# A change to a kernel

A Trainium2 kernel in Tile for eight cores. Each change is traced through the code before it is run; then its result is given, and at the end why.

## The inputs

From the reference program:

~~~python
kernel_name = 'mk_prb_d1_jaxref_r4_87a0d9'
~~~

The reference program's inputs, by name, type and shape, before any split over the cores:

~~~text
L0_attn_x: bfloat16 [2, 2048, 256]
L0_attn_Wq: bfloat16 [256, 256]
L0_attn_bq: bfloat16 [256]
L0_attn_Wk: bfloat16 [256, 256]
L0_attn_bk: bfloat16 [256]
L0_attn_Wv: bfloat16 [256, 256]
L0_attn_bv: bfloat16 [256]
L0_attn_Wo: bfloat16 [256, 256]
L0_attn_bo: bfloat16 [256]
L0_attn_relative_k: bfloat16 [511, 16]
L0_attn_relative_v: bfloat16 [511, 16]
L0_ffn_router_w: bfloat16 [8, 256]
L0_ffn_gate_w: bfloat16 [8, 256, 512]
L0_ffn_gate_b: bfloat16 [8, 512]
L0_ffn_up_w: bfloat16 [8, 256, 512]
L0_ffn_up_b: bfloat16 [8, 512]
L0_ffn_down_w: bfloat16 [8, 512, 256]
L0_ffn_down_b: bfloat16 [8, 256]
~~~

## The kernel

This version passes the check below. Parts that the changes do not touch are left out, as marked.

~~~python
import numpy as np
import concourse.bass as bass
from concourse import mybir
BF = mybir.dt.bfloat16
F32 = mybir.dt.float32
I32 = mybir.dt.int32
ALU = mybir.AluOpType
ACT = mybir.ActivationFunctionType
AX = mybir.AxisListType
ENG = mybir.EngineType
NB = 16
NCH = 8
UMIN = -796
TW = 1308
WMIN = -831
A1W = 768
NW1 = 448
NW2 = 708
EXT = 1535
SUM_LO, SUM_HI = 1e-25, 1e25
def input_shard_spec():
    return {"L0_attn_x": ("core_a", None, None)}
def band_kind(c, rb):
    lo, hi = 256 * c, 256 * c + 255
    if rb * 128 - hi > 255:
        return 1
    if rb * 128 + 127 - lo < -766:
        return -1
    return 0
def consts():
    parts = []
    parts.append(np.eye(128))
# ... lines 33 to 35 left out
    parts.append(bc)
# ... lines 37 to 39 left out
    parts.append(s.reshape(128, 64))
# ... lines 41 to 46 left out
    mk = np.zeros((128, 3, 2))
    for q in range(128):
        k, h2 = q % 32, (q // 32) % 2
        for kind in range(3):
            if k < 16 or (kind == 0 and k == 16) or (kind == 2 and k == 18):
                mk[q, kind, h2] = 1.0
    parts.append(mk.reshape(128, 6))
# ... lines 54 to 58 left out
    parts.append(m32)
# ... lines 60 to 62 left out
    parts.append(m8)
    parts.append(np.ones((128, 1)))
# ... lines 65 to 68 left out
    parts.append(er.reshape(128, 8))
    return np.concatenate(parts, axis=1).astype(np.float32)
def kernel(tc, ins, outs):
    nc = tc.nc
    out = outs[0]
    x = ins["L0_attn_x"]
    q64 = (nc.sync.partition_id() % 4) * 64
    relk = ins["L0_attn_relative_k"]
    relv = ins["L0_attn_relative_v"]
    CT = nc.inline_tensor(consts(), name="consts_tab")
    per_cm = tc.sbuf_pool(name="per", bufs=1)
    per = per_cm.__enter__()
    work_cm = tc.sbuf_pool(name="work", bufs=2)
    work = work_cm.__enter__()
    dram_cm = tc.tile_pool(name="dram", bufs=1, space=bass.MemoryType.DRAM)
# ... lines 84 to 89 stand in the diff
    ps_s = ps_s_cm.__enter__()
    ps_v_cm = tc.psum_pool(name="ps_v", bufs=1)
    ps_v = ps_v_cm.__enter__()
    ps_m_cm = tc.psum_pool(name="ps_m", bufs=1)
    ps_m = ps_m_cm.__enter__()
    xo = per.tile([128, 4, 256], BF, name="xo")
    for ch in range(2):
        src = x[0].rearrange("(t c r) d -> c r t d", t=4, c=2, r=256)[ch]
        nc.sync.dma_start(out=xo[64 * ch:64 * ch + 64], in_=src[bass.ds(q64, 64)])
    cf = per.tile([128, 353], F32, name="cf")
    nc.scalar.dma_start(out=cf[:], in_=CT[:, :])
    wsb = {}
    for nme in ("Wq", "Wk", "Wv", "Wo"):
        wsb[nme] = pro.tile([128, 2, 256], BF, name="w_" + nme)
    xb = pro.tile([128, NB, 256], BF, name="xb")
# ... lines 105 to 115 left out
    for a, t in ((0, 0), (1, 510)):
        nc.scalar.dma_start(out=rel8[:, a], in_=relk[t:t + 1].to_broadcast([8, 16]))
# ... lines 118 to 126 left out
    gub = pro.tile([32, 2, 128], BF, name="gub")
    nc.sync.dma_start(out=gub[:, 0], in_=ins["L0_ffn_gate_b"].rearrange("e (f p) -> (e f) p", p=128))
    nc.sync.dma_start(out=gub[:, 1], in_=ins["L0_ffn_up_b"].rearrange("e (f p) -> (e f) p", p=128))
    rk_sb = pro.tile([128, 4, 16], BF, name="rk_sb")
    nc.sync.dma_start(out=rk_sb[:, 0:3], in_=relk[0:384].rearrange("(t p) k -> p t k", p=128))
    nc.sync.dma_start(out=rk_sb[0:127, 3], in_=relk[384:511])
    bv3 = pro.tile([128, 256], BF, name="bv3")
    nc.sync.dma_start(out=bv3[:], in_=ins["L0_attn_bv"][:].unsqueeze(0).to_broadcast([128, 256]))
    rv2 = pro.tile([128, 2, 16], BF, name="rv2")
    for a, t in ((0, 0), (1, 510)):
        nc.sync.dma_start(out=rv2[:, a], in_=relv[t:t + 1].to_broadcast([128, 16]))
    experts = {}
    def load_expert(e):
        gw = wpool.tile([128, 2, 512], BF, name="gw")
        uw = wpool.tile([128, 2, 512], BF, name="uw")
        dw = wpool.tile([128, 4, 256], BF, name="dw")
        nc.sync.dma_start(out=gw[:], in_=ins["L0_ffn_gate_w"][e].rearrange("(k p) f -> p k f", p=128))
        nc.sync.dma_start(out=uw[:], in_=ins["L0_ffn_up_w"][e].rearrange("(k p) f -> p k f", p=128))
        nc.sync.dma_start(out=dw[:], in_=ins["L0_ffn_down_w"][e].rearrange("(k p) f -> p k f", p=128))
        experts[e] = (gw, uw, dw)
    load_expert(0)
    ext_v = dram.tile([EXT, 16], BF, name="ext_v")
    nc.sync.dma_start(out=ext_v[0:257], in_=relv[0:1].to_broadcast([257, 16]))
# ... lines 150 to 155 stand in the diff
    nc.sync.dma_start(out=dbo[0:8], in_=ins["L0_ffn_down_b"][:, :])
    nc.sync.dma_start(out=dbo[8:9], in_=ins["L0_attn_bo"][:].unsqueeze(0))
    rw = pro.tile([8, 256], BF, name="rw")
    nc.sync.dma_start(out=rw[:], in_=ins["L0_ffn_router_w"][:, :])
    cb = per.tile([128, 353], BF, name="cb")
    nc.vector.tensor_copy(cb[:], cf[:])
    identf = cf[:, 0:128]
    ident = cb[:, 0:128]
    bcb = cb[:, 128:256]
    ssel = cb[:, 256:320].rearrange("p (j m) -> p j m", j=2)
    mr = cb[:, 320:324]
    mq = cb[:, 324:328]
    mkf = cf[:, 328:334].rearrange("p (k h) -> p k h", k=3)
    m32 = cf[:, 334:336]
    m8 = cf[:, 336:344]
    onesf = cf[:, 344:345]
    E = per.tile([128, 8, 128], BF, name="E")
    nc.gpsimd.tensor_copy(E[:], cf[:, 345:353].unsqueeze(2).to_broadcast([128, 8, 128]))
    eps = per.tile([128, 1], F32, name="eps")
    nc.vector.memset(eps[:], -0.5)
    def ln_stats(src, n):
        mv = pro.tile([128, n, 2], F32, name="mv%d" % n, bufs=3)
        for j in range(n):
            st = pro.tile([128, 6], F32, name="bnst", bufs=4)
            nc.vector.bn_stats(st[:], src[:, j])
            nc.vector.bn_aggr(mv[:, j], st[:])
        ve = pro.tile([128, n], F32, name="ve%d" % n, bufs=3)
        nc.vector.tensor_scalar_add(ve[:], mv[:, :, 1], 1e-5)
        rs = pro.tile([128, n], F32, name="rs%d" % n, bufs=3)
        nc.gpsimd.tensor_tensor(rs[:], ve[:], eps[:].to_broadcast([128, n]), op=ALU.pow)
        nm = pro.tile([128, n], F32, name="nm%d" % n, bufs=3)
        nc.vector.scalar_tensor_tensor(nm[:], mv[:, :, 0], -1.0, rs[:], ALU.mult, ALU.mult)
        return mv, rs, nm
    rot = [0]
    def misc(shape, dt=F32):
        return ps_m.tile(shape, dt, name="m")
    def psum(shape, dt=F32):
        rot[0] += 1
        k = rot[0] % 4
        return misc(shape, dt) if k == 3 else ps_v.tile(shape, dt, name=("av", "ar0", "ar1")[k])
    mvo, rso, nmo = ln_stats(xo, 4)
    xn_o = pro.tile([128, 4, 256], BF, name="xn_o")
    for t in range(4):
        nc.vector.tensor_scalar(xn_o[:, t], xo[:, t], mvo[:, t, 0:1], rso[:, t:t + 1], ALU.subtract, ALU.mult)
    xnT = per.tile([128, 2, 512], BF, name="xnT")
    pt = psum([128, 2, 512], BF)
    for kt in range(2):
        for t in range(4):
            nc.tensor.transpose(pt[:, kt, 128 * t:128 * t + 128], xn_o[:, t, 128 * kt:128 * kt + 128], ident)
    nc.scalar.copy(xnT[:], pt[:])
    def wT(nme):
        pt = psum([128, 2, 256], BF)
        for o in range(2):
            for kt in range(2):
                nc.tensor.transpose(pt[:, kt, 128 * o:128 * o + 128], wsb[nme][:, o, 128 * kt:128 * kt + 128], ident)
        return pt
    rp = pro.tile([2, 8, 16], BF, name="rp")
    nc.vector.tensor_copy(rp[:], rel2[:].unsqueeze(1).to_broadcast([2, 8, 16]))
# ... lines 214 to 216 left out
    nc.vector.tensor_tensor(bqr[:], bqp[:].unsqueeze(2).to_broadcast([8, 2, 2, 16]), rel8[:].unsqueeze(1).to_broadcast([8, 2, 2, 16]), op=ALU.mult)
    bqs = pro.tile([8, 2, 2], F32, name="bqs")
    nc.vector.reduce_sum(bqs[:], bqr[:], axis=AX.X)
# ... lines 220 to 229 left out
    nc.vector.tensor_tensor(bqr4[:], bq44[:].unsqueeze(2).to_broadcast([4, 4, 2, 16]), rel8[0:4].unsqueeze(1).to_broadcast([4, 4, 2, 16]), op=ALU.mult)
    bqs4 = pro.tile([4, 4, 2], F32, name="bqs4")
    nc.vector.reduce_sum(bqs4[:], bqr4[:], axis=AX.X)
    nc.vector.tensor_copy(bqf[:, :, 16:20:2], bqs4[:])
    bq4 = pro.tile([16, 8, 16], F32, name="bq4")
    nc.vector.tensor_copy(bq4[:], bq16[:].unsqueeze(1).to_broadcast([16, 8, 16]))
    ptf = psum([128, 32])
    nc.tensor.transpose(ptf[:, 0:8], bqd[:].rearrange("t a h k -> t (a h k)"), identf[0:8, 0:8])
    nc.tensor.transpose(ptf[:, 8:12], bkd[:].rearrange("t h k -> t (h k)"), identf[0:4, 0:4])
    nc.tensor.transpose(ptf[:, 12:16], bqf[:].rearrange("t h k -> t (h k)"), identf[0:4, 0:4])
    nc.tensor.transpose(ptf[:, 16:32], bq4[:].rearrange("h r k -> h (r k)"), identf[0:16, 0:16])
    ptb = psum([128, 2], BF)
    nc.tensor.transpose(ptb[:], rp[:].rearrange("t h k -> t (h k)"), ident[0:2, 0:2])
    bias = per.tile([128, 32], F32, name="bias")
    nc.vector.tensor_copy(bias[:], ptf[:])
    kbias = per.tile([128, 4], F32, name="kbias")
    nc.vector.tensor_scalar_mul(kbias[:], bias[:, 8:12], 0.25)
    rcol = pro.tile([128, 2], F32, name="rcol")
    nc.vector.tensor_copy(rcol[:], ptb[:])
    Rsel = pro.tile([128, 8, 2], BF, name="Rsel")
    nc.vector.tensor_tensor(Rsel[:], m8.unsqueeze(2).to_broadcast([128, 8, 2]), rcol[:].unsqueeze(1).to_broadcast([128, 8, 2]), op=ALU.mult)
    bm = pro.tile([128, 2, 8], F32, name="bm")
# ... lines 252 to 258 stand in the diff
    pt = wT("Wq")
    v = pt[:].rearrange("p a (h k) -> p (a h) k", h=16)
    nc.vector.tensor_copy(wqP[:].rearrange("p a h k -> p (a h) k")[:, :, 0:16], v)
    nc.scalar.copy(wqR[:].rearrange("p a h r k -> p (a h) r k"), v.unsqueeze(2).to_broadcast([128, 32, 2, 16]))
    pr = psum([128, 2, 16, 2])
    for kt in range(2):
        for o in range(2):
            nc.tensor.matmul(pr[:, kt, 8 * o:8 * o + 8], wsb["Wq"][:, o, 128 * kt:128 * kt + 128], Rsel[:], start=True, stop=True)
    nc.vector.tensor_copy(wqP[:].rearrange("p a h k -> p (a h) k")[:, :, 16:20:2], pr[:].rearrange("p a h v -> p (a h) v"))
    pt = wT("Wk")
    nc.vector.tensor_copy(wkP[:].rearrange("p a h k -> p (a h) k")[:, :, 0:16], pt[:].rearrange("p a (h k) -> p (a h) k", h=16))
    pt = wT("Wv")
    nc.scalar.copy(wvT[:], pt[:])
    Qf = per.tile([128, 2, 4, 512], BF, name="Qf")
    bmf = pro.tile([128, 2, 4], F32, name="bmf")
    nc.vector.tensor_tensor(bmf[:], bias[:, 12:16].unsqueeze(1).to_broadcast([128, 2, 4]), m32.unsqueeze(2).to_broadcast([128, 2, 4]), op=ALU.mult)
    for hb in range(4):
        pq = psum([128, 512])
        for kt in range(2):
            nc.tensor.matmul(pq[:], wqP[:, kt, 4 * hb:4 * hb + 4].rearrange("p h k -> p (h k)"), xnT[:, kt], start=kt == 0, stop=kt == 1)
        nc.vector.tensor_scalar(Qf[:, 1, hb], pq[:], bias[:, 12 + hb:13 + hb], m32[:, 1:2], ALU.add, ALU.mult)
        nc.scalar.activation(Qf[:, 0, hb], pq[:], ACT.Identity, bias=bmf[:, 0, hb:hb + 1], scale=m32[:, 0:1])
    Kb = per.tile([128, 4, 2048], BF, name="Kb")
    Km = per.tile([128, 4, 2048], BF, name="Km")
    Vb = per.tile([128, NB, 288], BF, name="Vb")
    Vl = per.tile([128, 8, 288], BF, name="Vl")
    Vh = per.tile([128, 12, 288], BF, name="Vh")
    for vt in (Vb, Vh, Vl):
        nc.gpsimd.memset(vt[:, :, 16:272:17], 1.0)
        nc.gpsimd.memset(vt[:, :, 272:288], 1.0)
    bvl = bv3[:].rearrange("p (h k) -> p h k", h=16)
# ... lines 290 to 295 stand in the diff
        for j in range(4):
            if j % 2:
                nc.scalar.activation(xn[:, j], xb[:, 4 * g4 + j], ACT.Identity, bias=nm[:, j:j + 1], scale=rs[:, j:j + 1])
            else:
                nc.vector.tensor_scalar(xn[:, j], xb[:, 4 * g4 + j], mv[:, j, 0:1], rs[:, j:j + 1], ALU.subtract, ALU.mult)
        xbT = pro.tile([128, 2, 512], BF, name="xbT", bufs=2)
        pt = psum([128, 2, 512], BF)
        for kt in range(2):
            for j in range(4):
                nc.tensor.transpose(pt[:, kt, 128 * j:128 * j + 128], xn[:, j, 128 * kt:128 * kt + 128], ident)
        nc.vector.tensor_copy(xbT[:], pt[:])
        cs = slice(512 * g4, 512 * g4 + 512)
        for tp in range(2):
            pk = ps_s.tile([128, 2, 512], F32, name="s")
            for i in range(2):
                tt = 2 * tp + i
                for kt in range(2):
                    nc.tensor.matmul(pk[:, i], wkP[:, kt, 4 * tt:4 * tt + 4, :].rearrange("p h k -> p (h k)"), xbT[:, kt], start=kt == 0, stop=kt == 1)
                nc.scalar.activation(Kb[:, tt, cs], pk[:, i], ACT.Identity, bias=kbias[:, tt:tt + 1], scale=0.25)
        nc.sync.dma_start(out=Km[64:128, :, cs], in_=Kb[0:64, :, cs])
        nc.sync.dma_start(out=Km[0:64, :, cs], in_=Kb[64:128, :, cs])
        for jp in range(2):
            pv = psum([128, 2, 256])
            for i in range(2):
                j = 2 * jp + i
                for kt in range(2):
                    nc.tensor.matmul(pv[:, i], xbT[:, kt, 128 * j:128 * j + 128], wvT[:, kt], start=kt == 0, stop=kt == 1)
            for i in range(2):
                rb = 4 * g4 + 2 * jp + i
# ... lines 325 to 346 stand in the diff
        for kt in range(2):
            for hf in range(2):
                rhs = xnT[:, kt].rearrange("p (c f l) -> p c f l", c=8, f=2)[:, :, hf, :]
                nc.tensor.matmul(pq[64 * hf:64 * hf + 64], wqP[:, kt, 2 * p:2 * p + 2].rearrange("p h k -> p (h k)"), rhs, start=kt == 0, stop=kt == 1)
# ... lines 351 to 358 stand in the diff
                    rhs = xnT[:, kt].rearrange("p (c f g j i) -> p c f g j i", c=8, f=2, g=8, j=2)[:, :, hf, :, j, :]
                    r0 = 64 * hf + 32 * j
                    nc.tensor.matmul(pq[r0:r0 + 32], wqR[:, kt, h].rearrange("p r k -> p (r k)"), rhs, start=kt == 0, stop=kt == 1)
        for j in range(2):
# ... lines 363 to 438 stand in the diff
        if f == 0 and t0 == 0:
            hts[e] = work.tile([128, 4, 512], BF, name="hT", bufs=2)
        hT = hts[e]
        pgu = [pm([128, 512]), pm([128, 512])] if n == 512 else [pm([128, 2, 256])] * 2
        pg, pu = (pgu[0][:], pgu[1][:]) if n == 512 else (pgu[0][:, 0], pgu[0][:, 1])
        for w, po in ((gw, pg), (uw, pu)):
# ... lines 445 to 455 stand in the diff
    def ffn_down(e, tp, pm):
        dw = experts[e][2]
        hT = hts[e]
        pd = pm([128, 2, 256])
        for i in range(2):
            t = 2 * tp + i
            for f in range(4):
                nc.tensor.matmul(pd[:, i], hT[:, f, 128 * t:128 * t + 128], dw[:, f], start=f == 0, stop=f == 3)
            nc.vector.scalar_tensor_tensor(y[:, t], pd[:, i], pw[:, t, e:e + 1], y[:, t], ALU.mult, ALU.add)
    def ffn_quanta(e, pm, n):
# ... lines 466 to 485 stand in the diff
        return ks[0] if ks[0] == ks[1] else 0
    def scores_band(c, rb):
        kind = band_kind(c, rb)
        s = ps_s.tile([128, 2, 16, 32], F32, name="s")
        sf = s[:].rearrange("p f h l -> p f (h l)")
        for p in range(8):
            for hf in range(2):
                K = Kb if p % 2 == hf else Km
                nc.tensor.matmul(
                    sf[:, hf, 64 * p:64 * p + 64],
                    K[64 * hf:64 * hf + 64, p // 2, 128 * rb:128 * rb + 128],
                    Qk[64 * hf:64 * hf + 64, p, c].rearrange("p a b -> p (a b)"),
                    start=p == 0, stop=False, skip_group_check=True)
        if kind == 0:
            for g in range(8):
                u = 128 * rb - 256 * c - 4 * g - UMIN
                for hf in range(2):
                    nc.tensor.matmul(
                        s[:, hf, :, 4 * g:4 * g + 4], T[64 * hf:64 * hf + 64, u:u + 128],
                        Qb[64 * hf:64 * hf + 64, c, g].rearrange("p h i -> p (h i)"),
                        start=False, stop=g == 7, skip_group_check=True)
        else:
            a = (kind + 1) // 2
            for j in range(4):
                for hf in range(2):
                    nc.tensor.matmul(s[:, hf, j:16:4, :], E[:, 4 * a + j, :], Qf[:, a, :, 64 * c + 32 * hf:64 * c + 32 * hf + 32],
                                     start=False, stop=j == 3, skip_group_check=True)
        return s
    def scores_far(cc, rb, jp):
        a = 0 if far(cc, rb) < 0 else 1
        s = ps_s.tile([128, 2, 4, 128], F32, name="s")
        for hb in range(4):
            for j2 in range(2):
                r0 = 32 * (2 * jp + j2)
                nc.tensor.matmul(s[:, j2, hb], Kb[r0:r0 + 32, hb, 128 * rb:128 * rb + 128], Qf[r0:r0 + 32, a, hb, 128 * cc:128 * cc + 128],
                                 start=hb == 0, stop=hb == 3, skip_group_check=True, tile_position=(r0, 0))
        return s
    def flat(ap):
        return ap.rearrange("p a b c -> p (a b c)")
# ... lines 525 to 533 stand in the diff
    def order(cc):
        f = [rb for rb in range(NB) if far(cc, rb)]
        b = [rb for rb in range(NB) if not far(cc, rb)]
        if cc == 0:
            return [8, 9, 10, 11, 12, 13, 14, 15, 0, 6, 1, 7, 2, 3, 4, 5]
        o = []
        while f or b:
            if b:
                o.append(b.pop(0))
            if f and len(f) * 2 >= len(b):
                o.append(f.pop(0))
        return o
    orders = [order(cc) for cc in range(4)]
    bands = [[rb for rb in orders[c // 2] if band_kind(c, rb) == 0] for c in range(NCH)]
    def step_pv(cc, rb, P, acc):
        av, ar = acc
        f = far(cc, rb)
        for h in range(16):
            ct, hb = h % 4, h // 4
            if f:
                V, k0 = (Vl, rb) if f < 0 else (Vh, rb - 4)
                runs = [(V, k0, P[:].rearrange("p i n -> p (i n)")[:, 512 * ct + 128 * hb:512 * ct + 128 * hb + 128], 0, 128)]
            else:
                ks = [band_kind(2 * cc + i, rb) for i in range(2)]
                Pv = P[:].rearrange("p i (f h l) -> p i f h l", f=2, h=16)
                if ks[0] == ks[1]:
                    runs = [(Vb, rb, Pv.rearrange("p i f h l -> p (i f) h l")[:, :, h, :], 0, 128)]
                else:
                    runs = []
                    for i in range(2):
                        V, k0 = ((Vl, rb), (Vb, rb), (Vh, rb - 4))[ks[i] + 1]
                        runs.append((V, k0, Pv[:, i, :, h, :], 64 * i, 64))
            for V, k0, rhs, o, n in runs:
                nc.tensor.matmul(av[32 * ct:32 * ct + 32, 128 * hb + o:128 * hb + o + n], V[:, k0, 17 * h:17 * h + 32], rhs,
                                 start=rb == orders[cc][0] and hb == 0 and o == 0, stop=False, skip_group_check=True)
        for i in range(2):
            c = 2 * cc + i
            if band_kind(c, rb) == 0:
                Pv = P[:, i].rearrange("p (f h l) -> p f h l", f=2, h=16)
                for g in range(8):
                    for hf in range(2):
                        w = 128 * rb - 256 * c - 32 * hf - 4 * g - 3 - WMIN
                        At, w = (A1, w - A1W) if w >= A1W else (A2, w)
                        nc.tensor.matmul(ar[i][64 * hf:64 * hf + 64, 64 * g:64 * g + 64], At[:, 16 * w:16 * w + 64], Pv[:, hf, :, 4 * g:4 * g + 4],
                                         start=rb == bands[c][0] and g == 0, stop=rb == bands[c][-1], skip_group_check=True)
    def finish_steps(cc, acc):
        av, ar = acc
        st = {}
        o2 = work.tile([128, 2, 8, 16, 4], BF, name="o2", bufs=1)
        for i in range(2):
            nc.vector.tensor_tensor(o2[:, i].rearrange("p g h i -> p (g h) i"), ar[i][:].rearrange("p (a i) -> p a i", i=4), mr.unsqueeze(1).to_broadcast([128, 128, 4]), op=ALU.mult)
        def fin2():
            for hb in range(4):
                for hf in range(2):
                    for ct in range(4):
                        h = 4 * hb + ct
# ... lines 590 to 600 stand in the diff
            nc.tensor.matmul(pb[:], bcb, st["hl"][1][:], start=False, stop=True)
# ... lines 602 to 608 stand in the diff
            py = misc([128, 256])
            for hb in range(4):
                nc.tensor.matmul(py[:], st["at"][:, hb], woP[:, hb], start=hb == 0, stop=hb == 3)
            nc.vector.tensor_copy(yat[:, cc], py[:])
        return [fin2, fin3, fin4]
    mrow = dram.tile([NCH, 1024], BF, name="mrow")
    def redo(cc):
        mxt = late.tile([128, 2, 1024], BF, name="Pg", bufs=1)
        mx = mxt[:].rearrange("p i (f h l) -> p i f h l", f=2, h=16)
        for rb in range(NB):
            def upd(i, s):
                if far(cc, rb):
                    for j2 in range(2):
                        for k in range(2):
                            for hf in range(2):
                                d = mx[:, k, hf, 2 * i + j2:16:4, :]
                                v = s[:, j2, :, 64 * k + 32 * hf:64 * k + 32 * hf + 32]
                                if rb == 0:
                                    nc.vector.tensor_copy(d, v)
                                else:
                                    nc.vector.tensor_tensor(d, v, d, op=ALU.max)
                else:
                    d, v = flat(mx[:, i]), flat(s[:])
                    if rb == 0:
                        nc.vector.tensor_copy(d, v)
                    else:
                        nc.vector.tensor_tensor(d, v, d, op=ALU.max)
            step_scores(cc, rb, upd)
        for k in range(2):
            c = 2 * cc + k
            m8t = work.tile([128, 8], F32, name="m8t", bufs=1)
            pt = misc([128, 1024], BF)
            mf = flat(mx[:, k])
            for b in range(8):
                nc.tensor.transpose(pt[:, 128 * b:128 * b + 128], mf[:, 128 * b:128 * b + 128], ident)
            nc.vector.reduce_max(m8t[:], pt[:].rearrange("p (k r) -> p k r", k=8), axis=AX.X)
            mn = work.tile([128, 8], BF, name="mn", bufs=1)
            nc.vector.tensor_scalar_mul(mn[:], m8t[:], -1.0)
            nc.sync.dma_start(out=mrow[c].rearrange("(b p) -> p b", p=128), in_=mn[:])
            src = mrow[c:c + 1].rearrange("o (f p a l) -> o f p a l", f=2, p=8, a=2)
            for hf in range(2):
                for h2 in range(2):
                    r = 32 * (2 * hf + h2) + 17
                    if True:
                        nc.sync.dma_start(out=Qk[r:r + 1, :, c, h2, :], in_=src[:, hf, :, h2, :])
            srcf = mrow[c:c + 1].rearrange("o (f b j l) -> o f b j l", f=2, b=4, j=4)
            for j in range(4):
                for hf in range(2):
                    for a in range(2):
                        nc.sync.dma_start(out=Qf[32 * j + 17:32 * j + 18, a, :, 64 * c + 32 * hf:64 * c + 32 * hf + 32], in_=srcf[:, hf, :, j, :])
        acc = alloc_acc()
        for rb in orders[cc]:
# ... lines 661 to 698 stand in the diff
        if e >= 1 and e < 7:
            fillers += [lambda e=e, q0=qs[0]: (load_expert(e + 1), q0())] + qs[1:]
        else:
            fillers += qs
    nfill = len(fillers)
    todo = []
    pvq = []
    accs = {}
# ... lines 707 to 713 stand in the diff
            step_pv(cc, rb, P, accs[cc])
# ... lines 715 to 742 stand in the diff
~~~

## The check

Each version is built for the chip and then run in the instruction-level simulator with its race detector on. The run must end, and the outputs must be finite and agree with the reference within bounds. A version can fail by a data race, a semaphore race, a deadlock, NaN or inf, wrong values, a read of memory that it has not written, or a refusal by the build. The simulator fills memory that was never written with NaN and refuses most reads of bytes that still belong to an earlier tile. Tile gives a tile its slot at its first write; tiles of one tag take their slots in the order in which the code first writes them, while other ready work may be reordered; a deadlock over slots is found when the kernel is built. The race detector takes semaphore waits and drains, with what follows from them, as order. Queue order serves between TensorE's matmuls and transposes, except in the row-tile case below; on another engine it does not order a compute instruction's write after an earlier compute instruction's read, whatever the distance. It also counts as data races, when nothing orders them, two engines on one PSUM bank and 32-partition quadrant, reads included; two matmuls from different row tiles of one tiling mode into one bank and quadrant; and two Pool instructions in which different Q7 cores both read or both write the same 16 partitions, the cores being counted from each operand's start partition. A wait on an engine's compute instruction covers its earlier compute instructions. Most reads of SBUF or PSUM bytes last written under another tensor's name are refused, padding included.

## Change 1, to the kernel above

~~~diff
--- before.py
+++ after.py
@@ -84,6 +84,8 @@
     dram = dram_cm.__enter__()
     w_cm = tc.sbuf_pool(name="wts", bufs=2)
     wpool = w_cm.__enter__()
+    mid_cm = tc.sbuf_pool(name="mid", bufs=1)
+    mid = mid_cm.__enter__()
     pro_cm = tc.sbuf_pool(name="pro", bufs=1)
     pro = pro_cm.__enter__()
     ps_s_cm = tc.psum_pool(name="ps_s", bufs=2)
@@ -150,6 +152,13 @@
     nc.sync.dma_start(out=ext_v[257:768], in_=relv[:, :])
     nc.sync.dma_start(out=ext_v[768:1279], in_=relv[:, :])
     nc.sync.dma_start(out=ext_v[1279:1535], in_=relv[510:511].to_broadcast([256, 16]))
+    evf = ext_v[:].rearrange("a k -> (a k)")
+    def load_A(dst, w0, n):
+        base = evf[bass.ds((192 + w0 - q64) * 16, n * 16)]
+        src = bass.AP(base.tensor, base.offset, [[16, 128], [1, n * 16]], runtime_checks=base.runtime_checks, dep_tracking_offset=base.dep_tracking_offset)
+        nc.sync.dma_start(out=dst, in_=src)
+    A1 = per.tile([128, NW1 * 16], BF, name="A1")
+    load_A(A1[:], A1W, NW1)
     load_expert(1)
     load_w("Wo")
     dbo = pro.tile([9, 256], BF, name="dbo")
@@ -252,7 +261,7 @@
     nc.vector.tensor_tensor(bm[:], bias[:, 0:8].unsqueeze(1).to_broadcast([128, 2, 8]), mkf[:, 1].unsqueeze(2).to_broadcast([128, 2, 8]), op=ALU.mult)
     wqP = pro.tile([128, 2, 16, 32], BF, name="wqP")
     wkP = pro.tile([128, 2, 16, 32], BF, name="wkP")
-    wqR = pro.tile([128, 2, 16, 2, 16], BF, name="wqR")
+    wqR = mid.tile([128, 2, 16, 2, 16], BF, name="wqR")
     wvT = pro.tile([128, 2, 256], BF, name="wvT")
     nc.gpsimd.memset(wkP[:], 0.0)
     nc.gpsimd.memset(wqP[:], 0.0)
@@ -290,6 +299,29 @@
     rvb = [rv2[:, a].unsqueeze(1).to_broadcast([128, 16, 16]) for a in range(2)]
     def vview(vt, k):
         return vt[:, k, 0:272].rearrange("p (h k) -> p h k", h=16)[:, :, 0:16]
+    pt = psum([128, 64], BF)
+    for a in range(2):
+        nc.tensor.transpose(pt[:, 32 * a:32 * a + 32], gub[:, a], ident[0:32, 0:32])
+    gu = per.tile([128, 64], F32, name="gu")
+    nc.vector.tensor_copy(gu[:], pt[:])
+    gbh = per.tile([128, 32], F32, name="gbh")
+    nc.vector.tensor_scalar_mul(gbh[:], gu[:, 0:32], 0.5)
+    pt = psum([16, 512], BF)
+    for t in range(4):
+        n = 128 if t < 3 else 127
+        nc.tensor.transpose(pt[:, 128 * t:128 * t + n], rk_sb[0:n, t], ident[0:n, 0:n])
+    extT = pro.tile([16, EXT + 1], BF, name="extT")
+    nc.vector.tensor_copy(extT[:, 257:768], pt[:, 0:511])
+    nc.vector.tensor_copy(extT[:, 768:1279], pt[:, 0:511])
+    nc.vector.tensor_copy(extT[:, 0:257], pt[:, 0:1].to_broadcast([16, 257]))
+    nc.vector.tensor_copy(extT[:, 1279:1536], pt[:, 510:511].to_broadcast([16, 257]))
+    ext_k = dram.tile([16, EXT + 1], BF, name="ext_k")
+    nc.sync.dma_start(out=ext_k[:], in_=extT[:])
+    T = per.tile([128, TW], BF, name="T")
+    for hf in range(2):
+        for i in range(4):
+            r0 = 64 * hf + 16 * i
+            nc.sync.dma_start(out=T[r0:r0 + 16, :], in_=ext_k[:, bass.ds(227 - 32 * hf - i - q64, TW)])
     for g4 in G4:
         mv, rs, nm = ln_stats(xb[:, 4 * g4:4 * g4 + 4], 4)
         xn = pro.tile([128, 4, 256], BF, name="xn", bufs=2)
@@ -325,22 +357,6 @@
                 nc.vector.tensor_tensor(vview(Vb, rb), pv[:, i].rearrange("p (h k) -> p h k", h=16), bvl, op=ALU.add)
                 if rb >= 4:
                     nc.gpsimd.tensor_tensor(vview(Vh, rb - 4), vview(Vb, rb), rvb[1], op=ALU.add)
-    pt = psum([16, 512], BF)
-    for t in range(4):
-        n = 128 if t < 3 else 127
-        nc.tensor.transpose(pt[:, 128 * t:128 * t + n], rk_sb[0:n, t], ident[0:n, 0:n])
-    extT = pro.tile([16, EXT + 1], BF, name="extT")
-    nc.vector.tensor_copy(extT[:, 257:768], pt[:, 0:511])
-    nc.vector.tensor_copy(extT[:, 768:1279], pt[:, 0:511])
-    nc.vector.tensor_copy(extT[:, 0:257], pt[:, 0:1].to_broadcast([16, 257]))
-    nc.vector.tensor_copy(extT[:, 1279:1536], pt[:, 510:511].to_broadcast([16, 257]))
-    ext_k = dram.tile([16, EXT + 1], BF, name="ext_k")
-    nc.sync.dma_start(out=ext_k[:], in_=extT[:])
-    T = per.tile([128, TW], BF, name="T")
-    for hf in range(2):
-        for i in range(4):
-            r0 = 64 * hf + 16 * i
-            nc.sync.dma_start(out=T[r0:r0 + 16, :], in_=ext_k[:, bass.ds(227 - 32 * hf - i - q64, TW)])
     Qk = per.tile([128, 8, 8, 2, 32], BF, name="Qk")
     for p in range(8):
         pq = psum([128, 8, 32])
@@ -351,8 +367,8 @@
         nc.vector.tensor_scalar(Qk[:, p, :, 0, :], pq[:], bias[:, p:p + 1], mkf[:, 1, 0:1], ALU.add, ALU.mult)
         nc.scalar.activation(Qk[:, p, :, 1, :], pq[:], ACT.Identity, bias=bm[:, 1, p:p + 1], scale=mkf[:, 1, 1:2])
     Qb = per.tile([128, 8, 8, 16, 4], BF, name="Qb")
-    for h in range(16):
-        pq = psum([128, 8, 8, 2])
+    def qb_head(h):
+        pq = misc([128, 8, 8, 2])
         for kt in range(2):
             for hf in range(2):
                 for j in range(2):
@@ -363,76 +379,80 @@
             nc.vector.scalar_tensor_tensor(
                 Qb[:, :, :, h, 2 * j:2 * j + 2].rearrange("p c g i -> p (c g) i"), pq[:].rearrange("p c g i -> p (c g) i"), bias[:, 16 + h:17 + h],
                 mq[:, 2 * j:2 * j + 2].unsqueeze(1).to_broadcast([128, 64, 2]), ALU.add, ALU.mult)
-    pt = psum([128, 64], BF)
-    for a in range(2):
-        nc.tensor.transpose(pt[:, 32 * a:32 * a + 32], gub[:, a], ident[0:32, 0:32])
-    gu = per.tile([128, 64], F32, name="gu")
-    nc.vector.tensor_copy(gu[:], pt[:])
-    gbh = per.tile([128, 32], F32, name="gbh")
-    nc.vector.tensor_scalar_mul(gbh[:], gu[:, 0:32], 0.5)
-    xnf = pro.tile([128, 4, 256], F32, name="xnf")
+    pw = per.tile([128, 4, 8], F32, name="pw")
+    y = per.tile([128, 4, 256], F32, name="y")
+    xnf = mid.tile([128, 4, 256], F32, name="xnf")
     for t in range(4):
         nc.gpsimd.tensor_scalar(xnf[:, t], xo[:, t], mvo[:, t, 0:1], rso[:, t:t + 1], ALU.subtract, ALU.mult)
-    xnTf = pro.tile([128, 2, 512], F32, name="xnTf")
-    for kt in range(2):
-        pt = psum([128, 512])
+    xnTf = mid.tile([128, 2, 512], F32, name="xnTf")
+    rwf = mid.tile([8, 256], F32, name="rwf")
+    nc.vector.tensor_copy(rwf[:], rw[:])
+    dbf = mid.tile([9, 256], F32, name="dbf")
+    nc.vector.tensor_copy(dbf[:], dbo[:])
+    rwT = mid.tile([128, 2, 8], F32, name="rwT")
+    lgT = mid.tile([8, 512], F32, name="lgT")
+    pf = mid.tile([128, 4, 9], F32, name="pf")
+    nc.vector.memset(pf[:], 1.0)
+    pfT = mid.tile([9, 4, 128], F32, name="pfT")
+    def router_x(kt):
+        pt = misc([128, 512])
         for t in range(4):
             nc.tensor.transpose(pt[:, 128 * t:128 * t + 128], xnf[:, t, 128 * kt:128 * kt + 128], identf)
-        nc.scalar.copy(xnTf[:, kt], pt[:])
-    rwf = pro.tile([8, 256], F32, name="rwf")
-    nc.vector.tensor_copy(rwf[:], rw[:])
-    rwT = pro.tile([128, 2, 8], F32, name="rwT")
-    pt = psum([128, 2, 8])
-    for kt in range(2):
-        nc.tensor.transpose(pt[:, kt], rwf[:, 128 * kt:128 * kt + 128], identf[0:8, 0:8])
-    nc.vector.tensor_copy(rwT[:], pt[:])
-    pw = per.tile([128, 4, 8], F32, name="pw")
-    lg = pro.tile([128, 4, 8], F32, name="lg")
-    pt = psum([128, 4, 8])
-    for t in range(4):
+        nc.vector.tensor_copy(xnTf[:, kt], pt[:])
+    def router_w():
+        pt = misc([128, 2, 8])
         for kt in range(2):
-            nc.tensor.matmul(pt[:, t], xnTf[:, kt, 128 * t:128 * t + 128], rwT[:, kt], start=kt == 0, stop=kt == 1)
-    nc.vector.tensor_copy(lg[:], pt[:])
-    top = pro.tile([128, 4, 8], F32, name="top")
-    for t in range(4):
-        nc.vector.max(top[:, t], lg[:, t])
-    ex = pro.tile([128, 4, 8], F32, name="ex")
-    nc.vector.tensor_tensor(ex[:], lg[:], top[:, :, 0:1].to_broadcast([128, 4, 8]), op=ALU.subtract)
-    nc.scalar.activation(ex[:], ex[:], ACT.Exp)
-    mk = pro.tile([128, 4, 8], F32, name="mk")
-    nc.vector.tensor_tensor(mk[:], lg[:], top[:, :, 1:2].to_broadcast([128, 4, 8]), op=ALU.is_ge)
-    z = pro.tile([128, 4, 2], F32, name="z")
-    nc.vector.reduce_sum(z[:, :, 0:1], ex[:], axis=AX.X)
-    nc.vector.tensor_tensor(ex[:], ex[:], mk[:], op=ALU.mult)
-    nc.vector.reduce_sum(z[:, :, 1:2], ex[:], axis=AX.X)
-    den = pro.tile([128, 4, 1], F32, name="den")
-    nc.vector.scalar_tensor_tensor(den[:], z[:, :, 0:1], 1e-9, z[:, :, 1:2], ALU.mult, ALU.add)
-    nc.vector.reciprocal(den[:], den[:])
-    pf = pro.tile([128, 4, 9], F32, name="pf")
-    nc.vector.memset(pf[:], 1.0)
-    nc.vector.tensor_tensor(pf[:, :, 0:8], ex[:], den[:].to_broadcast([128, 4, 8]), op=ALU.mult)
-    nc.vector.tensor_scalar_mul(pw[:], pf[:, :, 0:8], 0.5)
-    dbf = pro.tile([9, 256], F32, name="dbf")
-    nc.vector.tensor_copy(dbf[:], dbo[:])
-    y = per.tile([128, 4, 256], F32, name="y")
-    pfT = pro.tile([9, 4, 128], F32, name="pfT")
-    pt = psum([9, 4, 128])
-    for t in range(4):
-        nc.tensor.transpose(pt[:, t], pf[:, t], identf)
-    nc.vector.tensor_copy(pfT[:], pt[:])
-    for t in range(4):
-        pt = psum([128, 256])
-        nc.tensor.matmul(pt[:], pfT[:, t], dbf[:], start=True, stop=True)
-        nc.vector.tensor_tensor(y[:, t], pt[:], xo[:, t], op=ALU.add)
-    woc = pro.tile([128, 2, 16, 32], BF, name="woc")
+            nc.tensor.transpose(pt[:, kt], rwf[:, 128 * kt:128 * kt + 128], identf[0:8, 0:8])
+        nc.vector.tensor_copy(rwT[:], pt[:])
+    def router_l():
+        pt = misc([8, 512])
+        for kt in range(2):
+            nc.tensor.matmul(pt[:], rwT[:, kt], xnTf[:, kt], start=kt == 0, stop=kt == 1)
+        nc.vector.tensor_copy(lgT[:], pt[:])
+    def router_p():
+        lg = mid.tile([128, 4, 8], F32, name="lg")
+        pt = misc([128, 4, 8])
+        for t in range(4):
+            nc.tensor.transpose(pt[:, t], lgT[:, 128 * t:128 * t + 128], identf[0:8, 0:8])
+        nc.vector.tensor_copy(lg[:], pt[:])
+        top = mid.tile([128, 4, 8], F32, name="top")
+        for t in range(4):
+            nc.vector.max(top[:, t], lg[:, t])
+        ex = mid.tile([128, 4, 8], F32, name="ex")
+        nc.vector.tensor_tensor(ex[:], lg[:], top[:, :, 0:1].to_broadcast([128, 4, 8]), op=ALU.subtract)
+        nc.scalar.activation(ex[:], ex[:], ACT.Exp)
+        mk = mid.tile([128, 4, 8], F32, name="mk")
+        nc.vector.tensor_tensor(mk[:], lg[:], top[:, :, 1:2].to_broadcast([128, 4, 8]), op=ALU.is_ge)
+        z = mid.tile([128, 4, 2], F32, name="z")
+        nc.vector.reduce_sum(z[:, :, 0:1], ex[:], axis=AX.X)
+        nc.vector.tensor_tensor(ex[:], ex[:], mk[:], op=ALU.mult)
+        nc.vector.reduce_sum(z[:, :, 1:2], ex[:], axis=AX.X)
+        den = mid.tile([128, 4, 1], F32, name="den")
+        nc.vector.scalar_tensor_tensor(den[:], z[:, :, 0:1], 1e-9, z[:, :, 1:2], ALU.mult, ALU.add)
+        nc.vector.reciprocal(den[:], den[:])
+        nc.vector.tensor_tensor(pf[:, :, 0:8], ex[:], den[:].to_broadcast([128, 4, 8]), op=ALU.mult)
+        nc.vector.tensor_scalar_mul(pw[:], pf[:, :, 0:8], 0.5)
+    def router_t():
+        pt = misc([9, 4, 128])
+        for t in range(4):
+            nc.tensor.transpose(pt[:, t], pf[:, t], identf)
+        nc.vector.tensor_copy(pfT[:], pt[:])
+    def router_y(tp):
+        pt = misc([128, 2, 256])
+        for i in range(2):
+            t = 2 * tp + i
+            nc.tensor.matmul(pt[:, i], pfT[:, t], dbf[:], start=True, stop=True)
+            nc.vector.tensor_tensor(y[:, t], pt[:, i], xo[:, t], op=ALU.add)
+    woc = mid.tile([128, 2, 16, 32], BF, name="woc")
     nc.gpsimd.memset(woc[:], 0.0)
     nc.gpsimd.tensor_copy(woc[:].rearrange("p o h k -> p (o h) k")[:, :, 0:16], wsb["Wo"][:].rearrange("p o (h k) -> p (o h) k", h=16))
     woP = per.tile([128, 4, 256], BF, name="woP")
-    pt = psum([128, 4, 256], BF)
-    for hb in range(4):
-        for o in range(2):
-            nc.tensor.transpose(pt[:, hb, 128 * o:128 * o + 128], woc[:, o, 4 * hb:4 * hb + 4, :].rearrange("p h k -> p (h k)"), ident)
-    nc.vector.tensor_copy(woP[:], pt[:])
+    def wo_t():
+        pt = misc([128, 4, 256], BF)
+        for hb in range(4):
+            for o in range(2):
+                nc.tensor.transpose(pt[:, hb, 128 * o:128 * o + 128], woc[:, o, 4 * hb:4 * hb + 4, :].rearrange("p h k -> p (h k)"), ident)
+        nc.vector.tensor_copy(woP[:], pt[:])
     hts = {}
     def ffn_up(e, f, pm, t0, n):
         gw, uw, _ = experts[e]
@@ -445,11 +465,11 @@
             for kt in range(2):
                 nc.tensor.matmul(po, w[:, kt, 128 * f:128 * f + 128], xnT[:, kt, t0:t0 + n], start=kt == 0, stop=kt == 1)
         j = 4 * e + f
-        th = work.tile([128, 512], BF, name="th")
+        th = work.tile([128, 256], BF, name="th", bufs=4)
         nc.scalar.activation(th[:, 0:n], pg, ACT.Tanh, bias=gbh[:, j:j + 1], scale=0.5)
-        ub = work.tile([128, 512], BF, name="ub")
+        ub = work.tile([128, 256], BF, name="ub", bufs=3)
         nc.vector.tensor_scalar_add(ub[:, 0:n], pu, gu[:, 32 + j:33 + j])
-        a1 = work.tile([128, 512], BF, name="a1")
+        a1 = work.tile([128, 256], BF, name="a1", bufs=4)
         nc.vector.scalar_tensor_tensor(a1[:, 0:n], pg, gu[:, j:j + 1], ub[:, 0:n], ALU.add, ALU.mult)
         nc.gpsimd.tensor_scalar_add(th[:, 0:n], th[:, 0:n], 1.0)
         nc.gpsimd.tensor_tensor(hT[:, f, t0:t0 + n], th[:, 0:n], a1[:, 0:n], op=ALU.mult)
@@ -466,20 +486,13 @@
         return [lambda f=f, t0=t0: ffn_up(e, f, pm, t0, n) for t0 in range(0, 512, n) for f in range(4)] + [lambda tp=tp: ffn_down(e, tp, pm) for tp in range(2)]
     for rb in range(8):
         nc.gpsimd.tensor_tensor(vview(Vl, rb), vview(Vb, rb), rvb[0], op=ALU.add)
-    evf = ext_v[:].rearrange("a k -> (a k)")
-    def load_A(dst, w0, n):
-        base = evf[bass.ds((192 + w0 - q64) * 16, n * 16)]
-        src = bass.AP(base.tensor, base.offset, [[16, 128], [1, n * 16]], runtime_checks=base.runtime_checks, dep_tracking_offset=base.dep_tracking_offset)
-        nc.sync.dma_start(out=dst, in_=src)
-    A1 = per.tile([128, NW1 * 16], BF, name="A1")
-    load_A(A1[:], A1W, NW1)
     pro_cm.__exit__(None, None, None)
     late_cm = tc.sbuf_pool(name="late", bufs=1, reuse_waits="tile")
     late = late_cm.__enter__()
     A2 = late.tile([128, NW2 * 16], BF, name="A2")
     load_A(A2[:], 0, NW2)
     yat = late.tile([128, 4, 256], F32, name="yat")
-    yo = late.tile([128, 4, 256], BF, name="yo")
+    yo = late.tile([128, 1026], BF, name="yo")
     rng = late.tile([128, 4, 2], F32, name="rng")
     def far(cc, rb):
         ks = [band_kind(2 * cc + a, rb) for a in range(2)]
@@ -525,9 +538,13 @@
     def step_scores(cc, rb, use):
         for i in range(2):
             use(i, scores_far(cc, rb, i) if far(cc, rb) else scores_band(2 * cc + i, rb))
-    def step_exp(cc, rb, name="P", bufs=4):
+    def step_exp(cc, rb, name="P", bufs=4, mid=None):
         P = late.tile([128, 2, 1024], BF, name=name, bufs=bufs)
-        step_scores(cc, rb, lambda i, s: nc.scalar.activation(P[:, i], flat(s[:]), ACT.Exp))
+        def use(i, s):
+            nc.scalar.activation(P[:, i], flat(s[:]), ACT.Exp)
+            if i == 0 and mid:
+                mid()
+        step_scores(cc, rb, use)
         return P
     def alloc_acc():
         return ps_v.tile([128, 512], F32, name="av"), [ps_v.tile([128, 512], F32, name="ar%d" % i) for i in range(2)]
@@ -590,11 +607,13 @@
                         for i in range(2):
                             o = 128 * hb + 64 * i + 32 * hf
                             nc.tensor.matmul(av[32 * ct:32 * ct + 32, o:o + 32], ssel[:, hf], o2[:, i, :, h, :], start=False, stop=True, skip_group_check=True)
+            avs = work.tile([128, 512], F32, name="avs", bufs=1)
+            nc.vector.tensor_copy(avs[:], av[:])
             hi = work.tile([128, 512], BF, name="hi", bufs=1)
-            nc.vector.tensor_copy(hi[:], av[:])
+            nc.vector.tensor_copy(hi[:], avs[:])
             lo = work.tile([128, 512], BF, name="lo", bufs=1)
-            nc.vector.tensor_tensor(lo[:], av[:], hi[:], op=ALU.subtract)
-            st["hl"] = hi, lo
+            nc.vector.tensor_tensor(lo[:], avs[:], hi[:], op=ALU.subtract)
+            st["hl"] = hi, lo, avs
         def fin3():
             pb = misc([128, 512])
             nc.tensor.matmul(pb[:], bcb, st["hl"][0][:], start=True, stop=False)
@@ -602,7 +621,7 @@
             rc = work.tile([128, 512], F32, name="rc", bufs=1)
             nc.vector.reciprocal(rc[:], pb[:])
             st["at"] = work.tile([128, 4, 128], BF, name="at", bufs=1)
-            nc.vector.tensor_tensor(st["at"][:].rearrange("p b l -> p (b l)"), av[:], rc[:], op=ALU.mult)
+            nc.vector.tensor_tensor(st["at"][:].rearrange("p b l -> p (b l)"), st["hl"][2][:], rc[:], op=ALU.mult)
             nc.vector.reduce_max(rng[:, cc, 0:1], rc[:], axis=AX.X)
             nc.vector.tensor_reduce(rng[:, cc, 1:2], rc[:], axis=AX.X, op=ALU.min)
         def fin4():
@@ -661,38 +680,48 @@
             step_pv(cc, rb, step_exp(cc, rb, "Pg", 1), acc)
         for stp in finish_steps(cc, acc):
             stp()
-    def guard(ccs):
-        mm = work.tile([128, 2], F32, name="mm")
-        nc.vector.reduce_max(mm[:, 0:1], rng[:, ccs[0]:ccs[-1] + 1, 0], axis=AX.X)
-        nc.vector.tensor_reduce(mm[:, 1:2], rng[:, ccs[0]:ccs[-1] + 1, 1], axis=AX.X, op=ALU.min)
-        ok = work.tile([128, 2], F32, name="ok")
-        nc.vector.tensor_scalar(ok[:, 0:1], mm[:, 0:1], 1.0 / SUM_LO, None, ALU.is_le)
-        nc.vector.scalar_tensor_tensor(ok[:, 1:2], mm[:, 1:2], 1.0 / SUM_HI, ok[:, 0:1], ALU.is_ge, ALU.mult)
-        pc = misc([1, 1])
-        nc.tensor.matmul(pc[:], ok[:, 1:2], onesf, start=True, stop=True)
-        cnt = work.tile([1, 1], I32, name="cnt")
-        nc.vector.tensor_copy(cnt[:], pc[:])
-        rv = nc.values_load(cnt[0:1, 0:1], min_val=0, max_val=128)
-        with tc.If(rv < 128, preferred_fallthrough_block=False):
-            for cc in ccs:
-                redo(cc)
-    def combine_and_send(ts):
-        n = len(ts)
-        for t in ts:
-            nc.vector.tensor_tensor(yo[:, t], y[:, t], yat[:, t], op=ALU.add)
-        every = late.tile([128, 8, n * 256], BF, name="every%d" % n)
-        with tc.collective(replica_groups=[list(range(8))], shared_outs=[every[:]], sems=1) as cc:
-            (recv,) = cc.sems
-            cc.remote_dma_broadcast_einops(every[:], yo[:, ts[0]:ts[0] + n].rearrange("p t d -> p (t d)"), remote_sem=recv, repeat="R p f -> S p R f")
-            cc.wait_inc(recv, 16, acquire=[every[:]])
-        ov = out[:, :, :].rearrange("b (t c q r) d -> b t c r q d", t=4, c=2, q=4)
+    ev = {}
+    def send(key, src, n):
+        if key not in ev:
+            ev[key] = late.tile([128, 8, n], BF, name="every%d" % key)
+        every = ev[key]
+        with tc.collective(replica_groups=[list(range(8))], shared_outs=[every[:]], sems=1) as cl:
+            (recv,) = cl.sems
+            cl.remote_dma_broadcast_einops(every[:], src, remote_sem=recv, repeat="R p f -> S p R f")
+            cl.wait_inc(recv, 16, acquire=[every[:]])
+        return every
+    ov = out[:, :, :].rearrange("b (t c q r) d -> b t c r q d", t=4, c=2, q=4)
+    def store(every, ts, engs):
         k = 0
         for i, t in enumerate(ts):
             for ch in range(2):
                 for b in range(2):
-                    eng = (nc.sync, nc.scalar)[k % 2] if n == 1 else nc.sync
+                    engs[k % len(engs)].dma_start(out=ov[b, t, ch], in_=every[64 * ch:64 * ch + 64, 4 * b:4 * b + 4, 256 * i:256 * i + 256])
                     k += 1
-                    eng.dma_start(out=ov[b, t, ch], in_=every[64 * ch:64 * ch + 64, 4 * b:4 * b + 4, 256 * i:256 * i + 256])
+    def combine(ts):
+        for t in ts:
+            nc.vector.tensor_tensor(yo[:, 256 * t:256 * t + 256], y[:, t], yat[:, t], op=ALU.add)
+    def check_range():
+        mm = work.tile([128, 2], F32, name="mm")
+        nc.vector.reduce_max(mm[:, 0:1], rng[:, :, 0], axis=AX.X)
+        nc.vector.tensor_reduce(mm[:, 1:2], rng[:, :, 1], axis=AX.X, op=ALU.min)
+        ok = work.tile([128, 1], F32, name="ok")
+        nc.vector.tensor_scalar(ok[:], mm[:, 0:1], 1.0 / SUM_LO, None, ALU.is_le)
+        nc.vector.scalar_tensor_tensor(yo[:, 1024:1025], mm[:, 1:2], 1.0 / SUM_HI, ok[:], ALU.is_ge, ALU.mult)
+    def guard(every):
+        okc = work.tile([128, 1], F32, name="okc")
+        nc.vector.tensor_reduce(okc[:], every[:, :, 256], axis=AX.X, op=ALU.min)
+        pc = misc([1, 1])
+        nc.tensor.matmul(pc[:], okc[:], onesf, start=True, stop=True)
+        cnt = work.tile([1, 1], I32, name="cnt")
+        nc.vector.tensor_copy(cnt[:], pc[:])
+        rv = nc.values_load(cnt[0:1, 0:1], min_val=0, max_val=128)
+        with tc.If(rv < 128):
+            for cc in range(4):
+                redo(cc)
+            for t in range(4):
+                combine([t])
+                store(send(1, yo[:, 256 * t:256 * t + 256], 256), [t], [nc.sync])
     fillers = []
     for e in range(8):
         qs = ffn_quanta(e, misc, 256)
@@ -707,7 +736,7 @@
     man_cm = tc.manual_schedule(engines={ENG.PE, ENG.Activation})
     man_cm.__enter__()
     def drain_pv(keep, most):
-        while len(pvq) > keep and most > 0 and not todo:
+        while len(pvq) > keep and most > 0 and not (todo and todo[0].__name__ == "fin2"):
             cc, rb, P = pvq.pop(0)
             if rb == orders[cc][0]:
                 accs[cc] = alloc_acc()
@@ -715,28 +744,38 @@
             most -= 1
             if rb == orders[cc][-1]:
                 todo.extend(finish_steps(cc, accs[cc]))
+    early = [lambda h=h: qb_head(h) for h in range(16)]
+    early += [lambda kt=kt: router_x(kt) for kt in range(2)] + [router_w, router_l, router_p, wo_t, router_t] + [lambda tp=tp: router_y(tp) for tp in range(2)]
     def fill(k):
-        if fillers and nfill - len(fillers) < nfill * (k + 1) / 57:
+        if fillers and nfill - len(fillers) < nfill * (k + 1) / 60:
             fillers.pop(0)()
     for k in range(64):
         cc, rb = k // NB, orders[k // NB][k % NB]
-        pvq.append((cc, rb, step_exp(cc, rb)))
-        fill(k)
+        if k < 8:
+            for _ in range(2):
+                early.pop(0)()
+        elif early:
+            early.pop(0)()
+            fill(k)
+        else:
+            fill(k)
+        pvq.append((cc, rb, step_exp(cc, rb, mid=lambda: fill(k) if k >= 8 else None)))
         if todo:
             todo.pop(0)()
-            if k > 48 and not todo:
-                guard([0, 1, 2])
         drain_pv(1, 2)
-        fill(k)
         if k == 58:
             while fillers:
                 fillers.pop(0)()
-            combine_and_send([0, 1, 2])
+            combine([0, 1, 2])
+            store(send(3, yo[:, 0:768], 768), [0, 1, 2], [nc.sync])
     drain_pv(0, 9)
     while todo:
         todo.pop(0)()
-    guard([3])
-    combine_and_send([3])
+    check_range()
+    combine([3])
+    last = send(2, yo[:, 768:1026], 258)
+    store(last, [3], [nc.sync, nc.scalar])
+    guard(last)
     man_cm.__exit__(None, None, None)
-    for cm in (ps_m_cm, ps_v_cm, ps_s_cm, late_cm, w_cm, dram_cm, work_cm, per_cm):
+    for cm in (ps_m_cm, ps_v_cm, ps_s_cm, late_cm, mid_cm, w_cm, dram_cm, work_cm, per_cm):
         cm.__exit__(None, None, None)
~~~

### Trace

1. Hunks in order.
   - Pool `mid` opens before `pro`.
   - `load_A` and `A1` (`per`, 448·16 bf16) move up, before `load_expert(1)`.
   - `wqR` moves from `pro` to `mid`.
   - `gu`, `gbh`, `extT`, `ext_k` and `T` move ahead of the `G4` loop.
   - The Q-bias loop becomes `qb_head(h)`, on PSUM tag `m`.
   - The router, `y` and `woP` become closures `router_x/w/l/p/t/y` and `wo_t`, also on tag `m`.
   - `th`, `ub`, `a1` shrink to 256 columns with 4, 3 and 4 slots.
   - `yo` becomes flat [128, 1026].
   - `step_exp` gains `mid`; `avs` copies `av`.
   - `guard` and `combine_and_send` become `send`, `store`, `combine`, `check_range` and `guard(every)`.
   - The main loop gains the list `early` and a new fill schedule.

2. Moved loads. `ext_v` receives rows 0:257, 257:768, 768:1279 and 1279:1535 before `load_A`. The row start is 192+768−q64, at most 960; adding 127 partitions and 448 rows ends at 1535 = EXT. For `T`, the start 227−32·hf−i−q64 is at least 227−32−3−192 = 0, and at most 227, so the end is at most 227+1308 = 1535, inside 1536. Both are in bounds, and the DRAM writes precede the reads as Tile dependencies. `extT` columns 0:257, 257:768, 768:1279 and 1279:1536 are all written. This closes.

3. Does anything moved to `mid` outlive data in `pro`? `qb_head` reads `wqR` (mid), `xnT`, `bias`, `mq` (per). Of what the router closures read, `xnf`, `xnTf`, `rwf`, `rwT`, `dbf`, `lgT`, `pf`, `pfT` are in `mid`, `xo` and `identf` in `per`. `rw`, `dbo` and `wsb["Wo"]` in `pro` are read by copies issued before `pro_cm.__exit__`. No closure names a `pro` tile, so this closes.

4. PSUM and operand checks. `ps_s` takes 2×2 banks, `ps_v` three and `ps_m` one: eight in all. `misc([128, 4, 256], BF)` is 2 KiB, `misc([8, 512])` 2 KiB, `misc([128, 2, 256])` 2 KiB; each is one bank. `router_l` has K=128, M=8, N=512, legal. The `lgT` transposes use an 8×8 identity. GpSimd touches no PSUM in the new lines. Closed.

5. Can the new `drain_pv` condition start the next `av` too early? It blocks only while `todo[0]` is `fin2`. `fin2` ends with `nc.vector.tensor_copy(avs[:], av[:])`, and `fin3` multiplies by `st["hl"][2]` (`avs`), so `av` has no reader after `fin2`. The `ar` tiles are read by the `o2` products, issued inside `finish_steps` at once. The slots are free before `alloc_acc` is called again. Closed.

6. Is `Qb` complete before a band step reads it? `early` starts with 16 `qb_head` entries, and k=0..7 pops two each, so all 16 are issued by k=7. With `orders[0]` beginning 8..15, the first eight steps have 128·8−511 = 513 > 255 and are far for both chunks, so `scores_band` is not called. k=8 takes rb=0, with `Qb` complete. Closed.

7. Is `y` written before `ffn_down` reads it? The other nine `early` entries are `router_x`(0), `router_x`(1), `router_w`, `router_l`, `router_p`, `wo_t`, `router_t`, `router_y`(0), `router_y`(1). From k=8 the branch `elif early: early.pop(0)(); fill(k)` pops one a step:
   - k=8 `router_x`(0), k=9 `router_x`(1), k=10 `router_w`, k=11 `router_l`
   - k=12 `router_p`, k=13 `wo_t`, k=14 `router_t`
   - k=15 `router_y`(0), k=16 `router_y`(1)

   Fillers: `ffn_quanta(e, misc, 256)` gives 2·4 = 8 ups and 2 downs, so `nfill` = 80. For e=0, `fillers += qs` keeps that order.

8. Fill trips. Each step from k=8 calls `fill(k)` twice, once in the branch and once through `mid=lambda: fill(k) if k >= 8 else None`. The limit is 80·(k+1)/60, which is 12 at k=8 and 17.3 at k=12, so every one of these calls pops. k=8 takes quanta 0,1; k=9 takes 2,3; k=10 takes 4,5; k=11 takes 6,7; k=12 takes 8,9. Quanta 8 and 9 are `ffn_down(0, 0)` and `ffn_down(0, 1)`.

9. That call issues `nc.vector.scalar_tensor_tensor(y[:, t], pd[:, i], pw[:, t, e:e + 1], y[:, t], ALU.mult, ALU.add)`, with `y[:, t]` as an input. `pw` was written by `router_p` just before at k=12. The removed block wrote `y` in the preamble; now the only initial writer is `router_y`, `nc.vector.tensor_tensor(y[:, t], pt[:, i], xo[:, t], op=ALU.add)`, issued at k=15 and k=16. Might a scheduler move it earlier? It comes later in the trace and overwrites `y`, so against the k=12 read it is a write after read; dependencies keep it behind. `y = per.tile(...)` gets no memset. The k=12 instruction thus reads `y[:, 0]` in bytes that no one has written under that name. The four slices of `y` are all read so at k=12. Even without a refusal, expert 0's share would be overwritten later.

10. The sent tile. `send(2, yo[:, 768:1026], 258)` reads columns 768..1025. `combine([3])` writes 768:1024 and `check_range` writes `yo[:, 1024:1025]`. Column 1025 has no writer: `combine([0, 1, 2])` covers 0:768 and no memset of `yo` stands in the code. `late` also follows `pro` in the stack, so that column may hold an earlier tile's bytes. This is a second read of unwritten memory, padding in this case, much later in the run.

11. Remaining places. `th`, `ub`, `a1` are used with n=256 only, which fits. The lambda over `k` runs within its own trip. `guard` reads `every[:, :, 256]`, column 1024 of `yo`, after `cl.wait_inc(recv, 16, acquire=[every[:]])`. `send(1, ...)` sits in the If, with its condition drawn from flags shared by all eight cores. The SBUF total cannot be formed from the printed lines.

12. Weighing. Two reads of never-written bytes stand on every schedule: `y` in `ffn_down(0, 0)` at k=12, then column 1025 of `yo` in the last broadcast. The first is met earlier. Nothing printed shows a cycle or an illegal operand that the build would refuse. The forecast is a failure on a read of unwritten memory.

Verdict before the run: it reads memory that it has not written, or goes out of bounds (chance of passing: 3 in 100).

### Result

The version was refused by the build.

~~~text
ValueError: Not enough space for pool "late" with 68.21875 kb per partition, max_allocated=0 in MemoryType.SB. There was 46.625 kb per partition left
Pool allocated at kernel.py:559
~~~

## Trying a fix

The message asks 68.21875 kb for `late` with 46.625 left. `late` holds `A2` 22.125, four `P` 16, `Pg` 4, `yat` 4, `yo` 2.03125, `rng` 0.03125 and `every3`, `every2`, `every1` 12, 4.03125 and 4. The change set this off by keeping `mid` open: its tiles take 18.78125 kb under `late`, beside `avs` and `every2`. A repair must find 21.59375 kb. Lifetimes differ, so names can share slots: one `every`, `Pg` in `P`, `yat` in the slot of `xnf`, and `o2`, `avs`, `rc` in those of `wqR`, `lgT`, `pfT`. That frees 22.03125 kb and keeps the delayed router. Two faults of steps 9 and 10 follow: `ffn_down(0, 0)` reads `y` before `router_y`, and column 1025 of `yo` is never written.

~~~diff
--- before.py
+++ after.py
@@ -492,5 +492,4 @@
     A2 = late.tile([128, NW2 * 16], BF, name="A2")
     load_A(A2[:], 0, NW2)
-    yat = late.tile([128, 4, 256], F32, name="yat")
     yo = late.tile([128, 1026], BF, name="yo")
     rng = late.tile([128, 4, 2], F32, name="rng")
@@ -597,5 +596,5 @@
         av, ar = acc
         st = {}
-        o2 = work.tile([128, 2, 8, 16, 4], BF, name="o2", bufs=1)
+        o2 = mid.tile([128, 2, 8, 16, 4], BF, name="wqR")
         for i in range(2):
             nc.vector.tensor_tensor(o2[:, i].rearrange("p g h i -> p (g h) i"), ar[i][:].rearrange("p (a i) -> p a i", i=4), mr.unsqueeze(1).to_broadcast([128, 128, 4]), op=ALU.mult)
@@ -608,5 +607,5 @@
                             o = 128 * hb + 64 * i + 32 * hf
                             nc.tensor.matmul(av[32 * ct:32 * ct + 32, o:o + 32], ssel[:, hf], o2[:, i, :, h, :], start=False, stop=True, skip_group_check=True)
-            avs = work.tile([128, 512], F32, name="avs", bufs=1)
+            avs = mid.tile([128, 512], F32, name="lgT")
             nc.vector.tensor_copy(avs[:], av[:])
             hi = work.tile([128, 512], BF, name="hi", bufs=1)
@@ -619,5 +618,5 @@
             nc.tensor.matmul(pb[:], bcb, st["hl"][0][:], start=True, stop=False)
             nc.tensor.matmul(pb[:], bcb, st["hl"][1][:], start=False, stop=True)
-            rc = work.tile([128, 512], F32, name="rc", bufs=1)
+            rc = mid.tile([128, 512], F32, name="pfT")
             nc.vector.reciprocal(rc[:], pb[:])
             st["at"] = work.tile([128, 4, 128], BF, name="at", bufs=1)
@@ -633,5 +632,5 @@
     mrow = dram.tile([NCH, 1024], BF, name="mrow")
     def redo(cc):
-        mxt = late.tile([128, 2, 1024], BF, name="Pg", bufs=1)
+        mxt = late.tile([128, 2, 1024], BF, name="P", bufs=4)
         mx = mxt[:].rearrange("p i (f h l) -> p i f h l", f=2, h=16)
         for rb in range(NB):
@@ -678,5 +677,5 @@
         acc = alloc_acc()
         for rb in orders[cc]:
-            step_pv(cc, rb, step_exp(cc, rb, "Pg", 1), acc)
+            step_pv(cc, rb, step_exp(cc, rb), acc)
         for stp in finish_steps(cc, acc):
             stp()
@@ -684,5 +683,5 @@
     def send(key, src, n):
         if key not in ev:
-            ev[key] = late.tile([128, 8, n], BF, name="every%d" % key)
+            ev[key] = late.tile([128, 8, n], BF, name="every")
         every = ev[key]
         with tc.collective(replica_groups=[list(range(8))], shared_outs=[every[:]], sems=1) as cl:
@@ -703,4 +702,5 @@
             nc.vector.tensor_tensor(yo[:, 256 * t:256 * t + 256], y[:, t], yat[:, t], op=ALU.add)
     def check_range():
+        nc.vector.memset(yo[:, 1025:1026], 0.0)
         mm = work.tile([128, 2], F32, name="mm")
         nc.vector.reduce_max(mm[:, 0:1], rng[:, :, 0], axis=AX.X)
@@ -756,5 +756,6 @@
                 early.pop(0)()
         elif early:
-            early.pop(0)()
+            for _ in range(min(2, len(early))):
+                early.pop(0)()
             fill(k)
         else:
@@ -763,4 +764,6 @@
         if todo:
             todo.pop(0)()
+        if k == 16:
+            yat = mid.tile([128, 4, 256], F32, name="xnf")
         drain_pv(1, 2)
         if k == 58:
~~~

`late` falls to 52.1875 kb and the space left rises to 52.625, so it fits by 0.4375 kb. Two `early` entries a step put `router_y(1)` ahead of quantum 8 at k=12, and the memset fills column 1025. Every old user of a shared slot in `mid` ends before k=16, when the first new one is made. The main risk is the shared `every` slot: remote writes must wait for the earlier stores, also inside the If. A further hidden fault is possible. Chance of passing: 66 in 100.

The patched version passed the check.

The run confirms that the pools now fit and that the patched version passes the whole check; it was not run on a chip. The patch cures the fault for the check and keeps the delayed router. It gives up some overlap: the last broadcast must wait for the stores from the shared `every` slot, and the router is spread over five steps instead of nine. No run tested the memset or the new pacing alone.

## Why change 1 failed

The deciding rule is the message's own: SBUF pools open at the same time must fit together, each tag counted at its largest tile times its slots. Before the change the router's temporaries sat in `pro`, which closes before `late` opens, so both could use the same bytes. `mid` stays open to the end and took that away. The growth of `late` and `work`, 5760 bytes, would by itself also have been more than the 2880 bytes that were free.

The other two faults fall under the check's rule that a version may not read memory it has not written. The removed preamble wrote `y` before any filler ran, and the old sends read whole 256-column slices that had been written.

On a chip. The build refuses this version, so no program exists and nothing reaches a chip.

The trace in hindsight. Step 11 gave up too soon: "The SBUF total cannot be formed from the printed lines." The growth can be formed. `mid` adds 19232 bytes beneath `late`, `late` itself grows by 4160 (`every2` and the wider `yo`), and `work` by 1600 (`avs` and `okc`, less the narrower `ub`). A growth of 24992 bytes per partition was reason to ask how much room the earlier kernel had; by the message and this sum it was 2880.

Step 3 looked at `mid` for lifetimes only and never asked what it costs while `late` is open. Step 12 weighed "a cycle or an illegal operand that the build would refuse" and left out capacity. Its forecast, "a failure on a read of unwritten memory", was false: the build refused the version first. A detail of step 5 is also wrong: `fin2` does not end with the copy into `avs`, since the writes of `hi` and `lo` follow it. That copy is the last read of `av`, so the step's conclusion holds.

The findings of steps 9 and 10 follow from the code, but no run showed them, since the build stopped first. The patched version has neither: both `router_y` calls come before expert 0's downs, and a memset writes column 1025.

To carry over. When a change moves tiles from a pool that closes early into one that stays open, or adds a tag, a wider tile or more slots to any pool, add up in bytes all pools wherever they are open together, each tag times its slots, against the usable SBUF per partition.
